# Graph attention layer: normalised node features, per-destination edge softmax, weighted sums

A Trainium2 kernel in Tile, and a series of changes to it. Each change is traced through the code, then its result is given.

Edges are cut into groups of 511, four groups to a quad and up to four quads to a super, and each group's destinations lie in a window of nodes. Indirect DMAs gather source rows into the eight quad slots of `ga_all`, `logits` forms attention logits in the PSUM tile `lg`, and `softmax` scans them per super and leaves the weights in `ex_ps`. `sums` weighs the gathered rows and multiplies blocks 1 to 3 by the one-hot `hot` into an `acc` bank; `complete_group` later closes the bank with block 0, whose row 0 carries the previous group's row. `divide` then normalises, adds `x` and stores rows of `out`. Generators stepped by `together` set the order of the code, and Tile adds the semaphores and gives each tile its slot.

## The inputs

The reference program's inputs, by name, type and shape:

~~~text
x: float32 [12500, 128]
src: int32 [200000]
dst: int32 [200000]
edge_attr_64: float32 [200000, 64]
L0_gnn_W_node: float32 [128, 128]
L0_gnn_W_edge: float32 [128, 64]
L0_gnn_a: float32 [4, 96]
~~~

## The kernel

This version passes the check below. Parts that the changes do not touch are left out, as marked.

~~~python
from contextlib import ExitStack
import concourse.bass as bass
import concourse.tile as tile
from concourse import mybir
from concourse.masks import make_identity
from concourse._compat import with_exitstack
F32 = mybir.dt.float32
BF16 = mybir.dt.bfloat16
I32 = mybir.dt.int32
AF = mybir.ActivationFunctionType
OP = mybir.AluOpType
AX = mybir.AxisListType
P = 128
H, HD = 4, 32
HW = HD + 1
D = H * HD
EPS = 1e-5
SLOPE = 0.2
LN2 = 0.6931471805599453
R_CNT, R_SRC, ROW = H * HW, H * HW + 1, H * HW + 5
J = 4
GE = J * P
NE = GE - 1
WIN = 96
SPAN = 92
QG = 4
SBG = 16
PIECES = 3
SIDE = PIECES * H
NODE_T = 9
AT_ONCE = 4
RAW, MORE = 4, 2
QUADS = 8
SETS = max(NODE_T, QG * J)
PAD = 1 << 20
def blocks(total, step):
    return [(i, min(step, total - i)) for i in range(0, total, step)]
# ... lines 38 to 56 left out
):
    nc = tc.nc
    NP = x.shape[0]
    G = dst_rows.shape[0]
    NT = NP // P
    assert NT * P == NP >= N + WIN and x.shape[1] == D == P
    consts = ctx.enter_context(tc.tile_pool(name="consts", bufs=1))
    dram = ctx.enter_context(tc.tile_pool(name="dram", bufs=1, space=bass.MemoryType.DRAM))
    table = dram.tile([NP, ROW], F32, name="table")
    side = dram.tile([NP, SIDE], BF16, name="side")
    ident = consts.tile([P, P], F32, name="ident")
    make_identity(nc, ident)
    eps = consts.tile([P, 1], F32, name="eps")
    nc.vector.memset(eps, EPS)
    part = consts.tile([P, 1], F32, name="part")
    nc.gpsimd.iota(part, pattern=[[0, 1]], base=0, channel_multiplier=1,
                   allow_small_or_imprecise_dtypes=True)
    lane = consts.tile([P, WIN], F32, name="lane")
    nc.gpsimd.iota(lane, pattern=[[1, WIN]], base=0, channel_multiplier=0,
                   allow_small_or_imprecise_dtypes=True)
    ones = consts.tile([P, P], F32, name="ones")
    nc.vector.memset(ones, 1.0)
    srci = consts.tile([P, G, J], I32, name="srci")
    slot = consts.tile([P, G, J], F32, name="slot")
    node_at = consts.tile([P, G], F32, name="node_at")
    is_last = consts.tile([P, G, J], BF16, name="is_last")
    base_row = consts.tile([1, G], I32, name="base_row")
    base_side = consts.tile([1, G], I32, name="base_side")
    cont = consts.tile([1, G], F32, name="cont")
    thru = consts.tile([1, G], F32, name="thru")
    flag = consts.tile([1, 1], I32, name="flag")
# ... lines 88 to 93 left out
    ga_all = consts.tile([P, QUADS, QG, J, ROW], F32, name="ga")
    GA, GATHERED = {}, set()
    def gather(q, rows, width, lo, hi):
        g0, m = quads[q]
        ga = GA[q] = ga_all[:, q % QUADS]
        for i in range(lo, hi):
            n = -(-min(E - (g0 + i) * NE + 1, GE) // P)
            if n < J:
                nc.vector.memset(ga[:, i, n:, :], 0.0)
            for j in range(n):
                nc.gpsimd.indirect_dma_start(
                    out=ga[:, i, j, 0:width], out_offset=None, in_=rows,
                    in_offset=bass.IndirectOffsetOnAxis(ap=srci[:, g0 + i, j:j + 1], axis=0))
    def held_gather(q, i, rows, width):
        nc.vector.memset(ga_all[0:1, q % QUADS, i, 0, 0:1], 0.0)
        gather(q, rows, width, i, i + 1)
    def together(*steps):
        steps = list(steps)
        while steps:
            steps = [st for st in steps if next(st, steps) is not steps]
    by_tile = lambda d, t0, T: d.rearrange("(p t) c -> p t c", p=P)[:, t0:t0 + T, :]
    with tc.manual_schedule():
# ... lines 116 to 122 left out
        def gather_early():
            q, i = early.pop(0)
            held_gather(q, i, x, D)
        wcat = consts.tile([P, ROW], F32, name="wcat")
        heads_of = lambda t: t[:, 0:H * HW].rearrange("p (h w) -> p h w", w=HW)
        wblk = consts.tile([P, 2 * H], F32, name="wblk")
        with tc.tile_pool(name="prep", bufs=1) as prep, tc.tile_pool(
            name="prep_ps", bufs=1, space=bass.MemoryType.PSUM
        ) as prep_ps:
            wn = prep.tile([P, D], F32, name="wn")
            nc.scalar.dma_start(wn, w_node)
            we = prep.tile([P, P], F32, name="we")
            nc.scalar.dma_start(we, w_edge2)
            ab = prep.tile([P, 3, H], F32, name="ab")
# ... lines 137 to 140 left out
            ws_ps = prep_ps.tile([P, 2, H], F32, name="ws_ps")
            nc.tensor.matmul(ws_ps, wn, ab[:, 0:2, :], start=True, stop=True)
            we_ps = prep_ps.tile([P, H], F32, name="we_ps")
# ... lines 144 to 150 left out
        def statistics(pool, rows, T):
            assert nc.vector.BN_STATS_DIM == 6
            stats = pool.tile([P, SETS, 6], F32, name="stats")
# ... lines 154 to 158 left out
            both = pool.tile([P, SETS, 2], F32, name="both")
            nc.vector.tensor_tensor(both[:, :T, :], two[:, :, 0, 1:3], two[:, :, 1, 1:3], op=OP.add)
            apart = pool.tile([P, SETS], F32, name="apart")
# ... lines 162 to 165 left out
            rstd = pool.tile([P, SETS], F32, name="rstd")
            nc.scalar.activation(rstd[:, :T], apart[:, :T], AF.Sqrt, bias=eps, scale=1 / D)
            nc.vector.reciprocal(rstd[:, :T], rstd[:, :T])
            shift = pool.tile([P, SETS], F32, name="shift")
# ... lines 170 to 172 left out
        def scaled(to, rows, T, rstd, shift):
            for t in range(T):
                nc.scalar.activation(to[:, t, :], rows[:, t, :], AF.Relu,
                                     bias=shift[:, t:t + 1], scale=rstd[:, t:t + 1])
                if t % 3 == 2 or t == T - 1:
                    yield
        RAWS = {}
        def gathered_inputs(q):
            return GA[q][:, :raws(q)].rearrange("p g j r -> p (g j) r")[:, :, 0:D]
        def raw_statistics(pool, q):
            RAWS[q] = yield from statistics(pool, gathered_inputs(q), raws(q) * J)
        def raw_scaled(q):
            rows = gathered_inputs(q)
            yield from scaled(rows, rows, raws(q) * J, *RAWS.pop(q))
        def several(n, *steps):
            k = 0
            for st in steps:
                for _ in st:
                    k += 1
                    if k % n == 0:
                        yield
        def converted(q, psum, turn_pool, copy):
# ... lines 195 to 197 left out
            def turned_over(i):
                hT_ps = psum.tile([P, 512], F32, name="acc")
                hT_ps = hT_ps.rearrange("p (j e) -> p j e", j=J)
                for j in range(J):
                    nc.tensor.transpose(hT_ps[:, j, :], ga[:, i, j, 0:D], ident)
                hT = turn_pool.tile([P, J, P], F32, name="hT_e", bufs=2)
                copy(hT, hT_ps)
                made.append(hT)
            turned_over(0)
            for i in range(m):
# ... lines 208 to 210 left out
                for k in range(J // 2):
                    row_ps = psum.tile([P, 512], F32, name="acc")
# ... lines 213 to 223 left out
        stay = ctx.enter_context(tc.tile_pool(name="stay", bufs=1))
        raw_pool = ctx.enter_context(tc.tile_pool(name="raw", bufs=2))
        load = ctx.enter_context(tc.tile_pool(name="load", bufs=3))
        EA, DB, PW = {}, {}, {}
        first = stay.tile([1, G], F32, name="first")
        last = stay.tile([1, G], F32, name="last")
        def fetch_edges(q):
            g0, m = quads[q]
            ea = EA[q] = load.tile([P, QG, 2, P], F32, name="ea")
            nc.sync.dma_start(ea[:, :m], edge_t[:, g0:g0 + m])
            db = DB[q] = load.tile([WIN, QG, GE], I32, name="db", bufs=2)
            nc.sync.dma_start(db[:, :m, :], dst.rearrange("(g e) -> g e", e=GE)[g0:g0 + m]
                              .unsqueeze(0).to_broadcast([WIN, m, GE]))
        with tc.tile_pool(name="node", bufs=2) as node, tc.tile_pool(
            name="node_ps", bufs=2, space=bass.MemoryType.PSUM
        ) as node_ps, tc.tile_pool(name="index", bufs=1) as index, tc.tile_pool(
            name="index_ps", bufs=1, space=bass.MemoryType.PSUM
        ) as index_ps:
            di = index.tile([P, G, J], I32, name="di")
            ends_i = index.tile([1, 2, G], I32, name="ends_i")
# ... lines 244 to 246 left out
            def indexed():
                own = index.tile([1, G], F32, name="own")
# ... lines 249 to 262 left out
                for k, of in enumerate((first, last)):
                    w = index_ps.tile([P, G], F32, name=f"wide{k}")
# ... lines 265 to 283 left out
            XT, HN, MV = {}, {}, {}
            tgt = node.tile([P, NT, H], F32, name="tgt", bufs=1)
            def load_nodes(b):
                if b < len(sets):
                    t0, T = sets[b]
                    XT[b] = node.tile([P, NODE_T, D], F32, name="xt", bufs=5)
                    nc.sync.dma_start(XT[b][:, :T, :], by_tile(x, t0, T))
            def node_statistics(b):
                if b < len(sets):
                    MV[b] = yield from statistics(node, XT[b], sets[b][1])
            def node_scaled(b):
                if b < len(sets):
                    HN[b] = node.tile([P, NODE_T, D], F32, name="hn", bufs=2)
                    yield from scaled(HN[b], XT.pop(b), sets[b][1], *MV.pop(b))
            waiting = []
            def turn_nodes(b, t1, m, row):
                hT_ps = node_ps.tile([P, 512], F32, name="hT_ps")
                hT_ps = hT_ps[:, 0:3 * P].rearrange("p (t e) -> p t e", e=P)
                for t in range(m):
                    nc.tensor.transpose(hT_ps[:, t, :], HN[b][:, t1 + t, :], ident)
                hT = node.tile([P, 3, P], F32, name="hT")
                nc.vector.tensor_copy(hT[:, :m, :], hT_ps[:, :m, :])
                waiting.append((b, t1, m, hT, row))
            def node_values():
                b, t1, m, hT, row = waiting.pop(0)
                row_ps = node_ps.tile([P, 512], F32, name="row_ps")
                row_ps = row_ps[:, 0:3 * 160].rearrange("p (t r) -> p t r", r=160)
# ... lines 311 to 321 left out
            def pieces():
                tp = node.tile([P, NT, PIECES, H], BF16, name="tp", bufs=1)
                for k in range(PIECES):
                    nc.vector.tensor_copy(tp[:, :, k, :], tgt)
                    if k < PIECES - 1:
                        nc.vector.tensor_tensor(tgt, tgt, tp[:, :, k, :], op=OP.subtract)
                nc.sync.dma_start(side.rearrange("(p t) c -> p (t c)", p=P),
                                  tp.rearrange("p t k h -> p (t k h)"))
# ... lines 330 to 336 left out
            for b, (t0, T) in enumerate(sets):
# ... lines 338 to 340 left out
                row = node.tile([P, NODE_T, ROW], F32, name="row")
                later = node_statistics(b + 2)
                soon = node_scaled(b + 1)
                for t1, m in blocks(T, 3):
                    turn_nodes(b, t1, m, row)
                    if len(waiting) > 1:
                        node_values()
                    next(later, None)
# ... lines 349 to 352 left out
                    if 4 <= b < 8:
                        next(index_steps, None)
                    if b >= len(sets) - 5:
                        next(norm_raw, None)
                together(later, soon)
            assert not early
            node_values()
            pieces()
            together(index_steps)
            together(norm_raw)
    per = SBG // QG
    ends = [2, 2], [3, 3, 2, 2, 2, 2]
    amid = max(nq - sum(ends[0]) - sum(ends[1]), 0)
    supers = []
    for m in ends[0] + [n for _, n in blocks(amid, per)] + ends[1]:
        q0 = sum(supers[-1]) if supers else 0
        supers += [(q0, min(m, nq - q0))] if q0 < nq else []
    of_quad = {q: s for s, (q0, m) in enumerate(supers) for q in range(q0, q0 + m)}
    assert sorted(of_quad) == list(range(nq))
    with tc.tile_pool(name="work", bufs=2) as work, \
            tc.tile_pool(name="turned", bufs=1) as turned, \
            tc.tile_pool(name="ps", bufs=1, space=bass.MemoryType.PSUM) as ps:
        XW, LG, AT, U, DR = {}, {}, {}, {}, {}
        const_ps = ps.tile([P, WIN + G + QG * H], F32, name="const_ps")
        lane_ps, node_ps = const_ps[:, 0:WIN], const_ps[:, WIN:WIN + G]
        share_ps = const_ps[0:WIN, WIN + G:].rearrange("p (g h) -> p g h", h=H)
        nc.vector.tensor_copy(lane_ps, lane)
        nc.vector.tensor_copy(node_ps, node_at)
        tops = consts.tile([1, H, len(supers) + 1], F32, name="tops")
        nc.vector.memset(tops, 0.0)
        def groups(s):
            q0, m = supers[s]
            g0 = quads[q0][0]
            return g0, quads[q0 + m - 1][0] + quads[q0 + m - 1][1] - g0
        U8 = mybir.dt.uint8
        def windows(of, size, g, n):
            return nc.values_load_multi_w_load_instructions(
                of[0:1, g:g + n], engines=[mybir.EngineType.SP], min_val=0, max_val=(N - 1) * size,
                skip_runtime_bounds_check_because="a destination's row, and that is a node")[1]
        as_bytes = lambda d: d.bitcast(U8)
        rows_at = lambda d, at, size, rows=SPAN: as_bytes(d.rearrange("n c -> (n c)"))[
            bass.ds(at, rows * size)].rearrange("(n c) -> n c", c=size)
        moved = lambda q: WIN if q >= nq - 2 else SPAN
        def fetch_windows(q):
            g0, m = quads[q]
            pw = PW[q] = load.tile([SPAN, QG, SIDE], BF16, name="pw")
            xw = XW[q] = work.tile([WIN, QG, D], F32, name="xw", bufs=8)
            at = windows(base_side, 2 * SIDE, g0, m)
            for i in range(m):
                nc.sync.dma_start(as_bytes(pw[:, i, :]), rows_at(side, at[i], 2 * SIDE))
            at = windows(base_row, 4 * D, g0, m)
            for i in range(m):
                nc.sync.dma_start(as_bytes(xw[0:moved(q), i, :]), rows_at(x, at[i], 4 * D, moved(q)))
        def fetch(q):
            if q not in EA:
                fetch_edges(q)
            fetch_windows(q)
            if q not in GATHERED:
                GATHERED.add(q)
                gather(q, table, ROW, raws(q), quads[q][1])
        def fetch_rows(s):
            g0, m = groups(s)
            dr = DR[s] = turned.tile([SBG * H, NE + 2], I32, name="dr", bufs=2)
            nc.sync.dma_start(dr[0:H * m, :],
                              dst_rows[g0:g0 + m, :].unsqueeze(0).to_broadcast([H, m, NE + 2]))
        def open_logits(q):
            if q == supers[of_quad[q]][0]:
                fetch_rows(of_quad[q])
            if q + 2 < nq:
                fetch(q + 2)
            AT[q] = work.tile([SPAN, QG, GE], BF16, name="at")
            LG[q] = ps.tile([P, QG, J, PIECES, H], F32, name="lg")
        def logits(q, i):
            g0, m = quads[q]
            if i >= m:
                return
            ea, db, at, lg = EA[q], DB[q], AT[q], LG[q]
            sw = PW[q][:, i, :]
            nc.vector.tensor_tensor(
                at[:, i, :], node_ps[0:SPAN, g0 + i:g0 + i + 1].to_broadcast([SPAN, GE]),
                db[0:SPAN, i, :],
                op=OP.is_equal)
            for w in range(2):
                for j in (2 * w, 2 * w + 1):
                    nc.tensor.matmul(lg[:, i, j].rearrange("p k h -> p (k h)"),
                                     at[:, i, j * P:(j + 1) * P], sw,
                                     start=i + j == 0, stop=False, skip_group_check=True)
                nc.tensor.matmul(lg[:, i, 2 * w:2 * w + 2, 0, :], ea[:, i, w, :], wblk,
                                 start=False, stop=True, skip_group_check=True)
        def add_sources(q):
            s = of_quad[q]
            g0, m = quads[q]
            s0, sm = groups(s)
            if s not in U:
                U[s] = turned.tile([P, J, SBG * H], F32, name="U", bufs=2)
            u = U[s][:, :, 0:sm * H].rearrange("p j (h g) -> p g j h", h=H)[:, g0 - s0:g0 - s0 + m]
            st = work.tile([P, QG, J, H], F32, name="st")
            nc.vector.tensor_reduce(st[:, :m], LG[q][:, :m].rearrange("p g j k h -> p g j h k"),
                                    AX.X, OP.add)
            nc.vector.tensor_tensor(u, st[:, :m], GA[q][:, :m, :, R_SRC:R_SRC + H], op=OP.add)
            for kept in (EA, DB, PW, AT, LG):
                del kept[q]
        class acc_pool:
            @staticmethod
            def tile(shape, dtype, name):
                return ps.tile(shape, dtype, name=name, bufs=3)
        XS = {}
        def run_on(n):
            unread = ps.tile([P, QG, J, PIECES, H], F32, name="lg")
            unread = unread.rearrange("p i j k h -> p (i j k h)")[:, 0:P]
            for _ in range(n):
                nc.tensor.matmul(unread, ident, ones, start=True, stop=True)
        def softmax(s):
            g0, m = groups(s)
            R = m * H
            dr = DR.pop(s)
            kp = turned.tile([SBG * H, GE + 1], F32, name="kp")
            nc.vector.tensor_tensor(kp[:R, 1:GE], dr[:R, 1:NE + 1], dr[:R, 0:NE], op=OP.is_equal)
            nc.vector.memset(kp[:R, GE:GE + 1], 0.0)
            same, same_next = kp[:R, 1:GE], kp[:R, 2:GE + 1]
            flush()
            u = U.pop(s)
            t_ps = ps.tile([SBG * H, GE], F32, name="t_ps")
            for j in range(J):
                nc.tensor.transpose(t_ps[:R, j * P:(j + 1) * P], u[:, j, :R], ident)
            low = turned.tile([P, NE], F32, name="low")
# ... lines 479 to 482 left out
            run = turned.tile([SBG * H, GE], F32, name="run")
            nc.vector.memset(run[:R, 0:1], 0.0)
            run_e = run[:R, 1:GE]
            nc.vector.tensor_tensor_scan(run_e, same, att, initial=0.0, op0=OP.mult, op1=OP.max)
            nc.scalar.copy(low[:R], att)
            ex_ps = ps.tile([P, 2 * J * SBG * H], F32, name="ex_ps", bufs=2)
            other = ex_ps[:, J * SBG * H:]
            row_ps = other[0:1, 0:R]
            nc.tensor.matmul(row_ps, run[:R, GE - 1:GE], ident[:R, :R], start=True, stop=True)
            yield
            ends = turned.tile([1, H, SBG + 1], F32, name="ends")
            nc.vector.tensor_copy(ends[:, :, 0], tops[:, :, s])
            for h in range(H):
                nc.vector.tensor_tensor_scan(ends[:, h, 1:m + 1], thru[:, g0:g0 + m],
                                             row_ps[:, h * m:(h + 1) * m], initial=tops[:, h, s:s + 1],
                                             op0=OP.mult, op1=OP.max)
            nc.vector.tensor_copy(tops[:, :, s + 1], ends[:, :, m])
            into = turned.tile([1, SBG * H], F32, name="into")
            nc.vector.tensor_tensor(into[:, :R].rearrange("o (h g) -> o h g", h=H), ends[:, :, 0:m],
                                    cont[:, g0:g0 + m].unsqueeze(1).to_broadcast([1, H, m]), op=OP.mult)
            col_ps = other[0:R, 0:1]
            nc.tensor.matmul(col_ps, into[:, :R], ones[0:1, 0:1], start=True, stop=True)
            if s == len(supers) - 1:
                run_on(8)
            yield
            col = turned.tile([SBG * H, 1], F32, name="col")
            nc.vector.tensor_copy(col[:R], col_ps)
            nc.vector.tensor_tensor_scan(att, same, att, initial=col[:R], op0=OP.mult, op1=OP.max)
            top = att
            nc.vector.tensor_tensor_scan(top[:, ::-1], same_next[:, ::-1], att[:, ::-1],
                                         initial=0.0, op0=OP.mult, op1=OP.max)
            ex = turned.tile([SBG * H, GE], F32, name="ex")
# ... lines 515 to 517 left out
            fac = turned.tile([SBG * H, 1], F32, name="fac")
# ... lines 519 to 521 left out
            diag = turned.tile([SBG * H, SBG * H], F32, name="diag")
            nc.vector.tensor_scalar(diag[:R, :R], ident[:R, :R], fac[:R], None, op0=OP.mult)
            yield
            for j in range(J):
                nc.tensor.transpose(ex_ps[:, j * SBG * H:j * SBG * H + R], ex[:R, j * P:(j + 1) * P],
                                    ident[:R, :R])
            other = acc_pool.tile([P, 512], F32, name="acc")
            fac_ps = other[:, 0:R]
            nc.tensor.matmul(fac_ps, ones[:R, :], diag[:R, :R], start=True, stop=True)
            facs = turned.tile([P, SBG * H], F32, name="facs", bufs=2)
            nc.scalar.copy(facs[:, :R], fac_ps)
            top_ps = other[:, 512 - J * SBG * H:].rearrange("p (j r) -> p j r", j=J)[:, :, 0:R]
            for j in range(J):
                nc.tensor.transpose(top_ps[:, j, :], run[:R, j * P:(j + 1) * P], ident[:R, :R])
            if s == len(supers) - 1:
                run_on(1)
            xs = turned.tile([P, J, SBG * (H + 1)], F32, name="xs", bufs=2)
            nc.vector.memset(xs[:, :, 0:m], 1.0)
            nc.scalar.copy(xs[:, :, m:m + R], top_ps)
            XS[s] = ex_ps[:, 0:J * SBG * H].rearrange("p (j r) -> p j r", j=J), xs, facs
            yield
        begun = []
        state = {}
        def complete():
            division = state.pop("division", None)
            if begun:
                complete_group(*begun.pop())
            if division:
                divide(*division)
        def complete_group(q, i, ga, hot, pt, acc, fc):
            g0, m = quads[q]
            g = g0 + i
            if g:
                before = state["before"]
                nc.vector.tensor_tensor(
                    ga[0:1, i, 0, 0:H * HW].rearrange("p (h w) -> p h w", w=HW),
                    before[WIN:WIN + 1, 0:H * HW].rearrange("p (h w) -> p h w", w=HW),
                    fc.unsqueeze(2).to_broadcast([1, H, HW]), op=OP.mult)
                nc.scalar.copy(ga[0:1, i, 0, R_CNT:R_CNT + 1], before[WIN:WIN + 1, R_CNT:R_CNT + 1])
            nc.tensor.matmul(acc, hot[:, i, 0, :], ga[:, i, 0, :], start=False, stop=True)
            nc.scalar.copy(pt[:, i, :], acc)
            state["before"] = acc
            parts = {nq - 1: (2, 3), nq - 2: (2,), nq - 3: (3,)}.get(q, ())
            if i + 1 in parts or i == m - 1:
                lo = max([k for k in parts if k <= i], default=0)
                den = work.tile([WIN, QG, H], F32, name="den")[0:moved(q)]
                nc.scalar.activation(den[:, lo:i + 1, :], pt[0:moved(q), lo:i + 1, R_SRC:R_SRC + H],
                                     AF.Exp, scale=-1.0)
                state["division"] = q, pt, den, lo, i + 1
        FREE = 2
        HOT, RES = {}, {}
        def marks(q):
            g0, m = quads[q]
            hot = work.tile([P, QG, J, WIN + 1], F32, name="hot", bufs=3)
            nc.scalar.copy(hot[:, :m, :, WIN], is_last[:, g0:g0 + m, :])
            if q >= nq - FREE:
                for i in range(m):
                    for j in range(J):
                        nc.gpsimd.tensor_scalar(hot[:, i, j, 0:WIN], lane, slot[:, g0 + i, j:j + 1],
                                                None, op0=OP.is_equal)
            return hot
        def sums(q):
            g0, m = quads[q]
            s = of_quad[q]
            s0, sm = groups(s)
            ga = GA.pop(q)
            heads = lambda t: t[:, :, 0:sm * H].rearrange("p j (h g) -> p j h g", h=H)
            ex, xs, facs = XS[s]
            fc = facs[WIN:WIN + 1, 0:sm * H].rearrange("p (h g) -> p h g", h=H)
            pt = work.tile([WIN + 1, QG, ROW], F32, name="pt", bufs=3)
            hot = HOT.pop(q) if q in HOT else marks(q)
            beside = xs[:, :, 0:sm * (H + 1)].rearrange("p j (h g) -> p g j h", g=sm)
            nc.scalar.copy(ga[:, :m, :, R_CNT:R_SRC + H], beside[:, g0 - s0:g0 - s0 + m])
            def weigh(i):
                if i < m:
                    val = ga[:, i, :, 0:H * HW].rearrange("p j (h w) -> p j h w", w=HW)
                    weight = heads(ex)[:, :, :, g0 + i - s0]
                    nc.vector.tensor_tensor(
                        val, val, weight.unsqueeze(3).to_broadcast([P, J, H, HW]), op=OP.mult)
            ahead = 1 if q >= nq - 2 else 0
            for i in range(ahead):
                weigh(i)
            for i in range(m):
                g = g0 + i
                if q == nq - 1 - FREE and i == 1:
                    for k in range(FREE):
                        HOT[nq - FREE + k] = marks(nq - FREE + k)
                weigh(i + ahead)
                if q < nq - FREE:
                    nc.vector.tensor_tensor(
                        hot[:, i, :, 0:WIN], lane_ps.unsqueeze(1).to_broadcast([P, J, WIN]),
                        slot[:, g, :].unsqueeze(2).to_broadcast([P, J, WIN]), op=OP.is_equal)
                acc = ps.tile([P, 512], F32, name="acc", bufs=3)[0:WIN + 1, 0:ROW]
                for j in range(1, J):
                    nc.tensor.matmul(acc, hot[:, i, j, :], ga[:, i, j, :], start=j == 1, stop=False)
                complete()
                begun.append((q, i, ga, hot, pt, acc, fc[:, :, g - s0]))
                yield
        def divide(q, pt, den, lo, hi):
            n, R = hi - lo, moved(q)
            xw = XW[q][0:R, lo:hi]
            pt = pt[0:R, lo:hi]
            den = den[:, lo:hi]
            others = work.tile([WIN, QG], F32, name="others")[0:R]
            nc.vector.tensor_scalar(others[:, :n], pt[:, :, R_CNT], -1.0, float(E),
                                    op0=OP.mult, op1=OP.add)
            nc.vector.tensor_tensor(den, den, others[:, :n].unsqueeze(2).to_broadcast([R, n, H]),
                                    op=OP.mult)
            val = pt[:, :, 0:H * HW].rearrange("p g (h w) -> p g h w", w=HW)
            nc.vector.tensor_tensor(den, den, val[:, :, :, HD], op=OP.add)
            nc.vector.reciprocal(share_ps[0:R, :n, :], den)
            if not lo:
                RES[q] = work.tile([WIN, QG, D], F32, name="res")[0:R]
            res = RES[q][:, lo:hi]
            nc.vector.tensor_tensor(
                res[:, :n, :].rearrange("p g (h d) -> p g h d", d=HD), val[:, :, :, 0:HD],
                share_ps[0:R, :n, :].unsqueeze(3).to_broadcast([R, n, H, HD]), op=OP.mult)
            add = nc.gpsimd if q == nq - 2 or q == nq - 3 and lo else nc.vector
            add.tensor_tensor(res[:, :n, :], res[:, :n, :], xw, op=OP.add)
            at = windows(base_row, 4 * D, quads[q][0] + lo, n)
            for i in range(n):
                nc.sync.dma_start(rows_at(out, at[i], 4 * D, R), as_bytes(res[:, i, :]))
        def all_logits(q):
            flush()
            open_logits(q)
            for i in range(QG):
                logits(q, i)
                yield
            state["logits"] = q
        def flush():
            if "logits" in state:
                add_sources(state.pop("logits"))
        def late(q, copy=nc.scalar.copy):
            return [converted(q, acc_pool, work, copy)]
        def normed(q):
            return several(2, raw_statistics(raw_pool, q), raw_scaled(q))
        def checked():
            bad = turned.tile([1, 2, G], F32, name="bad")
            nc.vector.tensor_tensor(bad[:, 0, :], last, first, op=OP.subtract)
            yield
            nc.vector.tensor_scalar(bad[:, 0, :], bad[:, 0, :], float(SPAN - 1), None, op0=OP.is_gt)
            yield
            nc.vector.tensor_tensor(bad[:, 1, 1:G], first[:, 1:G], first[:, 0:G - 1],
                                    op=OP.subtract)
            yield
            nc.vector.tensor_scalar(bad[:, 1, 1:G], bad[:, 1, 1:G], float(SPAN), None, op0=OP.is_gt)
            nc.vector.tensor_scalar(bad[:, 1, 0:1], first[:, G - 1:G], float(N - SPAN), None,
                                    op0=OP.is_lt)
            yield
            fell = turned.tile([P, -(-G // P)], F32, name="fell")
            nc.vector.memset(fell, 0.0)
            for k, (g0, n) in enumerate(blocks(G, P)):
                rows = turned.tile([P, NE + 1], I32, name="rows")
                nc.scalar.dma_start(rows[:n], dst_rows[g0:g0 + n, 0:NE + 1])
                yield
                falls = turned.tile([P, NE], F32, name="low")
# ... lines 678 to 680 left out
            fell_ps = acc_pool.tile([P, 512], F32, name="acc")[0:1, 0:fell.shape[1]]
            nc.tensor.matmul(fell_ps, ones[:, 0:1], fell, start=True, stop=True)
            worst = turned.tile([1, 3], F32, name="worst")
# ... lines 684 to 686 left out
            yield
            nc.vector.tensor_tensor(worst[:, 2:3], worst[:, 0:1], worst[:, 1:2], op=OP.add)
            nc.vector.tensor_scalar(worst[:, 2:3], worst[:, 2:3], 0.5, None, op0=OP.is_gt)
            nc.vector.tensor_copy(flag, worst[:, 2:3])
            yield
        with tc.manual_schedule():
            for q in range(min(2, nq)):
                fetch(q)
            on_vector = nc.vector.tensor_copy
            assert supers[0] == (0, 2) and supers[1] == (2, 2)
            held = [(q, i) for q in range(raw, min(QUADS, nq)) for i in range(raws(q), quads[q][1])]
            GATHERED.update(range(raw, QUADS))
            def some(*numbers):
                for n in numbers:
                    for _ in range(min(n, len(held))):
                        held_gather(*held.pop(0), table, ROW)
                    yield
            together(some(2, 0, 1, 0, 1), *late(0, on_vector), normed(1))
            together(some(1, 0, 1, 0, 1), *late(1, on_vector), all_logits(0), normed(2))
            together(some(0, 0, 1), all_logits(1), raw_statistics(raw_pool, 3))
            check_steps = checked()
            for s, (q0, m) in enumerate(supers):
                ahead = list(range(q0 + m, sum(supers[s + 1]))) if s + 1 < len(supers) else []
                now, ahead = ahead[:1], ahead[1:]
                beside = [sums(q0 - 1)] if s not in (0, 2) else [] if s else late(2) + [raw_scaled(3)]
                beside += late(raw) if s == 1 else []
                if s == len(supers) - 1:
                    for _ in range(2):
                        next(beside[0])
                if not s:
                    beside.insert(0, some(1, 1, 1, 1, 1, len(held)))
                together(*beside, *map(all_logits, now), softmax(s))
                assert not held
                for k in range(m if s == 1 else m - 1):
                    now, ahead = ahead[:1], ahead[1:]
                    together(sums(q0 + k), *map(all_logits, now), *([] if s else [normed(raw)]))
                    if s > 4:
                        next(check_steps, None)
                if s < 2:
                    complete()
                for a in ahead:
                    together(all_logits(a))
                if not s:
                    together(*late(3))
            flush()
            together(check_steps)
            last_sums = sums(nq - 1)
            next(last_sums)
            redo = nc.values_load(flag[0:1, 0:1], min_val=0, max_val=1)
            together(last_sums)
            complete()
            complete()
    with tc.If(redo > 0):
        tile_any_order(tc, x, src, dst, edge_t, table, side, wblk, ident, part, out, by_tile, E)
@with_exitstack
def tile_any_order(ctx, tc, x, src, dst, edge_t, table, side, wblk, ident, part, out, by_tile, E):
    nc = tc.nc
    NP, EP = x.shape[0], src.shape[0]
    NT = NP // P
    pool = ctx.enter_context(tc.tile_pool(name="any", bufs=1))
    psum = ctx.enter_context(tc.tile_pool(name="any_ps", bufs=1, space=bass.MemoryType.PSUM))
    dram = ctx.enter_context(tc.tile_pool(name="any_dram", bufs=1, space=bass.MemoryType.DRAM))
    states = dram.tile([NP + P, ROW], F32, name="states")
    zero = pool.tile([P, 9, ROW], F32, name="zero")
# ... lines 751 to 754 left out
    trash = pool.tile([P, 1], F32, name="trash")
    nc.vector.tensor_scalar(trash, part, float(NP), None, op0=OP.add)
    mid = pool.tile([P, 1], F32, name="mid")
    nc.vector.memset(mid, 63.0 * LN2)
    power = pool.tile([P, 1], F32, name="power")
    nc.scalar.activation(power, part, AF.Exp, bias=mid, scale=-LN2)
    bound = pool.tile([P, 1], F32, name="bound")
    nc.vector.tensor_scalar(bound, power, 2.5, None, op0=OP.mult)
    pairs = edge_t.rearrange("k g w p -> k (g w) p")
    src_c = src.rearrange("(c p o) -> c p o", p=P, o=1)
    dst_c = dst.rearrange("(c p o) -> c p o", p=P, o=1)
    with tc.For_i(0, EP // (2 * P), 1) as pair:
        eT = pool.tile([P, 1, P], F32, name="any_eT")
        nc.sync.dma_start(eT, pairs[:, bass.ds(pair, 1), :])
        lg = psum.tile([P, 2, H], F32, name="any_lg")
        nc.tensor.matmul(lg, eT[:, 0, :], wblk, start=True, stop=True)
        for c in range(2):
            si = pool.tile([P, 1], I32, name="any_si")
            di = pool.tile([P, 1], I32, name="any_di")
            nc.sync.dma_start(si, src_c[bass.ds(pair * 2 + c, 1)].rearrange("c p o -> (c p) o"))
            nc.sync.dma_start(di, dst_c[bass.ds(pair * 2 + c, 1)].rearrange("c p o -> (c p) o"))
            dfl = pool.tile([P, 1], F32, name="any_df")
            nc.vector.tensor_scalar(dfl, di, float(NP - 1), None, op0=OP.min)
            nc.vector.tensor_copy(di, dfl)
            ga = pool.tile([P, ROW], F32, name="any_ga")
            tg = pool.tile([P, SIDE], BF16, name="any_tg")
            st = pool.tile([P, ROW], F32, name="any_st")
# ... lines 782 to 786 left out
            dT = psum.tile([P, P], F32, name="any_dT")
            nc.tensor.transpose(dT, dfl.to_broadcast([P, P]), ident)
            same = pool.tile([P, P], F32, name="any_same")
            nc.vector.tensor_tensor(same, dT, dfl.to_broadcast([P, P]), op=OP.is_equal)
            att = pool.tile([P, H], F32, name="any_att")
# ... lines 792 to 796 left out
            aT = psum.tile([P, H, P], F32, name="any_aT")
            for h in range(H):
                nc.tensor.transpose(aT[:, h, :], att[:, h:h + 1].to_broadcast([P, P]), ident)
            masked = pool.tile([P, H, P], F32, name="any_masked")
            nc.vector.tensor_tensor(masked, aT, same.unsqueeze(1).to_broadcast([P, H, P]), op=OP.mult)
            top = pool.tile([P, H], F32, name="any_top")
# ... lines 803 to 805 left out
            ex = pool.tile([P, 2, H], F32, name="any_ex")
# ... lines 807 to 813 left out
            sums = psum.tile([P, ROW], F32, name="any_sums")
# ... lines 815 to 820 left out
            late = pool.tile([P, 2], F32, name="any_late")
# ... lines 822 to 824 left out
            ati = pool.tile([P, 1], I32, name="any_ati")
# ... lines 826 to 829 left out
    for t0, T in blocks(NT, 9):
        tab = pool.tile([P, 9, ROW], F32, name="any_tab")
        nc.sync.dma_start(tab[:, :T, :], by_tile(states[0:NP], t0, T))
        xt = pool.tile([P, 9, D], F32, name="any_xt")
        nc.sync.dma_start(xt[:, :T, :], by_tile(x, t0, T))
        others = pool.tile([P, 9], F32, name="any_others")
        nc.vector.tensor_scalar(others[:, :T], tab[:, :T, R_CNT], -1.0, float(E),
                                op0=OP.mult, op1=OP.add)
        den = pool.tile([P, 9, H], F32, name="any_den")
# ... lines 839 to 844 left out
        res = pool.tile([P, 9, D], F32, name="any_res")
# ... lines 846 to 850 left out
_INS = ['x', 'src', 'dst', 'edge_attr_64', 'L0_gnn_W_node', 'L0_gnn_W_edge', 'L0_gnn_a']
def laid_out(x, src, dst, edge, w_node, w_edge, a):
    import numpy as np
    N, E = x.shape[0], src.shape[0]
    G = -(-E // NE)
    NP = -(-(N + WIN) // P) * P
    fill = G * NE - E
    def grouped(v, pad):
        v = np.concatenate([v, np.full((fill, *v.shape[1:]), pad, v.dtype)])
        v = v.reshape(G, NE, *v.shape[1:])
        return np.concatenate([np.full((G, 1, *v.shape[2:]), pad, v.dtype), v], 1)
# ... lines 862 to 887 left out
def kernel(**inputs):
# ... lines 889 to 895 left out
    for name, v in laid_out(*[_np.asarray(inputs[n]) for n in _INS]).items():
        v = _np.ascontiguousarray(v)
        arrays[f"in_{name}_dram"] = v
        args.append(nc.dram_tensor(f"in_{name}_dram", v.shape, _mybir.dt.from_np(v.dtype), kind="ExternalInput").ap())
    N, E = inputs["x"].shape[0], inputs["src"].shape[0]
    args.append(nc.dram_tensor("out_0_dram", arrays["in_x_dram"].shape, _mybir.dt.float32, kind="ExternalOutput").ap())
# ... lines 902 to 906 left out
~~~

## The check

Each version is built for the chip and then run in the instruction-level simulator with its race detector on. The run must end, and the outputs must be finite and agree with the reference within bounds. A version can fail by a data race (a PSUM bank conflict among them), a semaphore race, a deadlock, NaN or inf, wrong values, a read of memory that it has not written, or a refusal by the build. The simulator fills memory that was never written with NaN and refuses most reads of bytes that still belong to an earlier tile. Tile gives a tile its slot at its first write; tiles of one tag take their slots in the order in which the code first writes them, while other ready work may be reordered; a deadlock over slots is found when the kernel is built.

## Change 1, to the kernel above

This one passes the check and is taken as given; some later changes start from it.

~~~diff
--- before.py
+++ after.py
@@ -540,13 +540,15 @@
             nc.scalar.copy(xs[:, :, m:m + R], top_ps)
             XS[s] = ex_ps[:, 0:J * SBG * H].rearrange("p (j r) -> p j r", j=J), xs, facs
             yield
-        begun = []
+        begun, divisions = [], []
         state = {}
-        def complete():
-            division = state.pop("division", None)
-            if begun:
-                complete_group(*begun.pop())
-            if division:
+        under_way = lambda q: 2 if supers[3][0] <= q < nq - 2 else 1
+        def complete(left=0):
+            due = list(divisions)
+            divisions.clear()
+            while len(begun) > left:
+                complete_group(*begun.pop(0))
+            for division in due:
                 divide(*division)
         def complete_group(q, i, ga, hot, pt, acc, fc):
             g0, m = quads[q]
@@ -567,7 +569,7 @@
                 den = work.tile([WIN, QG, H], F32, name="den")[0:moved(q)]
                 nc.scalar.activation(den[:, lo:i + 1, :], pt[0:moved(q), lo:i + 1, R_SRC:R_SRC + H],
                                      AF.Exp, scale=-1.0)
-                state["division"] = q, pt, den, lo, i + 1
+                divisions.append((q, pt, den, lo, i + 1))
         FREE = 2
         HOT, RES = {}, {}
         def marks(q):
~~~

## Change 2, to the kernel above

~~~diff
--- before.py
+++ after.py
@@ -710,18 +710,27 @@
                 now, ahead = ahead[:1], ahead[1:]
                 beside = [sums(q0 - 1)] if s not in (0, 2) else [] if s else late(2) + [raw_scaled(3)]
                 beside += late(raw) if s == 1 else []
+                turned_stage = softmax(s)
                 if s == len(supers) - 1:
+                    next(turned_stage)
+                    redo = nc.values_load(flag[0:1, 0:1], min_val=0, max_val=1)
                     for _ in range(2):
                         next(beside[0])
+                    state["held"] = True
                 if not s:
                     beside.insert(0, some(1, 1, 1, 1, 1, len(held)))
-                together(*beside, *map(all_logits, now), softmax(s))
+                if s == len(supers) - 1:
+                    together(turned_stage, *beside)
+                else:
+                    together(*beside, *map(all_logits, now), turned_stage)
                 assert not held
                 for k in range(m if s == 1 else m - 1):
                     now, ahead = ahead[:1], ahead[1:]
                     together(sums(q0 + k), *map(all_logits, now), *([] if s else [normed(raw)]))
                     if s > 4:
                         next(check_steps, None)
+                if s == len(supers) - 2:
+                    together(check_steps)
                 if s < 2:
                     complete()
                 for a in ahead:
@@ -729,10 +738,7 @@
                 if not s:
                     together(*late(3))
             flush()
-            together(check_steps)
             last_sums = sums(nq - 1)
-            next(last_sums)
-            redo = nc.values_load(flag[0:1, 0:1], min_val=0, max_val=1)
             together(last_sums)
             complete()
             complete()
~~~

The change moves `together(check_steps)` to the trip of the last super but one, loads `redo` during the last super, and there puts the first step of `softmax` ahead of `sums`. Two things are to be checked: whether the slots of `acc`, `lg`, `ex_ps` and `low` come free in the new order of first writes, and whether `flag` has its final value when `values_load` reads it.

`low` has one slot, shared with `falls`. `checked` is stepped only after the trip's `softmax` has been drained, it is exhausted by `together(check_steps)` at the latest, and `next(turned_stage)` comes a trip later, so these uses follow one another. `flush()` in that first step reads the last quad's `lg` before `run_on` writes the tag's one slot; `now` is empty there, so no logits are left to open. `ex_ps` has two slots: super s - 2's was last read by `sums(q0 - 1)` in the trip before, so super s takes it while s - 1's is still read. `acc` has three: `begun` and `state["before"]` keep two, and `fell_ps`, each new group and `other` take the third in turn, as each `complete()` frees the older one.

`nc.vector.tensor_copy(flag, worst[:, 2:3])` belongs to the last step of `checked`, which is finished by trip `len(supers) - 2` at the latest. `values_load` stands in the next trip, so Tile makes it wait for that write. Everything the write needs comes earlier in the code, so `redo` holds the final value.

Verdict: it passes the check.

Result: the version passed the check.

## Change 3, on top of change 1

~~~diff
--- before.py
+++ after.py
@@ -557,12 +557,12 @@
                 before = state["before"]
                 nc.vector.tensor_tensor(
                     ga[0:1, i, 0, 0:H * HW].rearrange("p (h w) -> p h w", w=HW),
-                    before[WIN:WIN + 1, 0:H * HW].rearrange("p (h w) -> p h w", w=HW),
+                    before[:, 0:H * HW].rearrange("p (h w) -> p h w", w=HW),
                     fc.unsqueeze(2).to_broadcast([1, H, HW]), op=OP.mult)
-                nc.scalar.copy(ga[0:1, i, 0, R_CNT:R_CNT + 1], before[WIN:WIN + 1, R_CNT:R_CNT + 1])
+                nc.scalar.copy(ga[0:1, i, 0, R_CNT:R_CNT + 1], before[:, R_CNT:R_CNT + 1])
             nc.tensor.matmul(acc, hot[:, i, 0, :], ga[:, i, 0, :], start=False, stop=True)
             nc.scalar.copy(pt[:, i, :], acc)
-            state["before"] = acc
+            state["before"] = pt[WIN:WIN + 1, i, :]
             parts = {nq - 1: (2, 3), nq - 2: (2,), nq - 3: (3,)}.get(q, ())
             if i + 1 in parts or i == m - 1:
                 lo = max([k for k in parts if k <= i], default=0)
@@ -613,10 +613,13 @@
                     nc.vector.tensor_tensor(
                         hot[:, i, :, 0:WIN], lane_ps.unsqueeze(1).to_broadcast([P, J, WIN]),
                         slot[:, g, :].unsqueeze(2).to_broadcast([P, J, WIN]), op=OP.is_equal)
-                acc = ps.tile([P, 512], F32, name="acc", bufs=3)[0:WIN + 1, 0:ROW]
+                half = i % 2 * (under_way(q) - 1)
+                if not half:
+                    bank = acc_pool.tile([P, 512], F32, name="acc")
+                acc = bank[0:WIN + 1, half * 256:half * 256 + ROW]
                 for j in range(1, J):
                     nc.tensor.matmul(acc, hot[:, i, j, :], ga[:, i, j, :], start=j == 1, stop=False)
-                complete()
+                complete(under_way(q) - 1)
                 begun.append((q, i, ga, hot, pt, acc, fc[:, :, g - s0]))
                 yield
         def divide(q, pt, den, lo, hi):
~~~

The change carries the previous group's row from `pt` instead of `acc`, leaves two groups begun in the middle quads, and puts such pairs in halves of one `bank`. Two things are to be checked: whether a `start=j == 1` matmul in one half preserves accumulation of a group open in the other, and whether `gather` refills a `ga_all` slot only after `complete_group` has finished with it.

`half` is `i % 2` in the middle quads, so groups 0 and 1 share one 2 KiB `bank`. Group 1's `start=j == 1` matmul is issued while group 0 sits in `begun`. The Trainium skill's PSUM page says such a start clears the written bits of the whole bank on its quadrants, so group 0's `start=False` closing matmul overwrites blocks 1 to 3.

In supers of four, `all_logits(q)` steps after `sums(q - 5)`, whose first `complete(1)` leaves group 3 of quad q - 6 open; `fetch(q + 2)` then refills that slot, modulo 8. Both faults spoil values, but the build stops earlier, on a slot.

At `i == 1` of quad nq - 3, `begun` holds (nq - 4, 3) and (nq - 3, 0), and `marks` precedes `complete(1)`. The three `hot` slots belong to nq - 4, nq - 3 and nq - 2. The `nc.scalar.copy` and `nc.gpsimd.tensor_scalar` for nq - 1 wait for nq - 4's closing matmul; that needs the carried count's `nc.scalar.copy`, which `tc.manual_schedule()` keeps in code order, behind the waiting copy on ScalarE's strict FIFO. Nothing moves.

Verdict: it deadlocks.

Result: the version deadlocked.

~~~text
DeadlockException: Deadlock detected!
Tile hot_20386 (needed by I-20388, InstTensorScalarPtr from kernel.py::582) is waiting for a slot of tag 'hot' (without tag= or offset=, a tile's tag is its name) of pool 'work' (bufs=3); all of that tag's slots are held by hot_20256, hot_20355, hot_20368.
If the tiles on a line above must be live at the same time, raise bufs= for their tag or give some of them another tag.
  line 907, in kernel: with _tile.TileContext(nc) as tc:
~~~

## Change 4, to the kernel above

~~~diff
--- before.py
+++ after.py
@@ -555,12 +555,12 @@
                 before = state["before"]
                 nc.vector.tensor_tensor(
                     ga[0:1, i, 0, 0:H * HW].rearrange("p (h w) -> p h w", w=HW),
-                    before[WIN:WIN + 1, 0:H * HW].rearrange("p (h w) -> p h w", w=HW),
+                    before[:, 0:H * HW].rearrange("p (h w) -> p h w", w=HW),
                     fc.unsqueeze(2).to_broadcast([1, H, HW]), op=OP.mult)
-                nc.scalar.copy(ga[0:1, i, 0, R_CNT:R_CNT + 1], before[WIN:WIN + 1, R_CNT:R_CNT + 1])
+                nc.scalar.copy(ga[0:1, i, 0, R_CNT:R_CNT + 1], before[:, R_CNT:R_CNT + 1])
             nc.tensor.matmul(acc, hot[:, i, 0, :], ga[:, i, 0, :], start=False, stop=True)
             nc.scalar.copy(pt[:, i, :], acc)
-            state["before"] = acc
+            state["before"] = pt[WIN:WIN + 1, i, :]
             parts = {nq - 1: (2, 3), nq - 2: (2,), nq - 3: (3,)}.get(q, ())
             if i + 1 in parts or i == m - 1:
                 lo = max([k for k in parts if k <= i], default=0)
~~~

The change has `complete_group` take the previous group's carried row from partition `WIN` of `pt` in SBUF instead of from `acc` in PSUM. Two things are to be checked: whether the `pt` row is written, and its slot still held, when the next group reads it across a quad boundary, and whether the vector multiply's two SBUF inputs, `before` and `fc`, start in the same quadrant.

`nc.scalar.copy(pt[:, i, :], acc)` writes all 97 partitions and all `ROW` columns of group i, row `WIN` and column `R_CNT` among them. `state["before"]` is set on the next line, and its readers stand in the next `complete_group` call, so Tile sees a write followed by its reads. At a boundary, group 0 of quad q + 1 reads quad q's `pt`. That tag has three slots, and the slot is wanted again at the first write of quad q + 3, in a `complete_group` call two quads later. `divide` of quad q reads the same tile after the carried row in the same `complete()` or, after the extra `complete()` of the first two supers, one call before it, so the row adds at most one group to the tile's lifetime.

`WIN` is 96, so `before` starts at partition 96, and `fc` is cut from `facs[WIN:WIN + 1, ...]`, which starts there too. The Trainium skill's VectorE page asks that two SBUF inputs start in one quadrant; partitions 96 to 127 are one. The output at partition 0 of `ga` is no input, and the count's `nc.scalar.copy` has a single input. The carried fp32 values are those of `acc`.

Verdict: it passes the check.

Result: the version passed the check.

## Change 5, on top of change 1

~~~diff
--- before.py
+++ after.py
@@ -378,6 +378,8 @@
         share_ps = const_ps[0:WIN, WIN + G:].rearrange("p (g h) -> p g h", h=H)
         nc.vector.tensor_copy(lane_ps, lane)
         nc.vector.tensor_copy(node_ps, node_at)
+        lg_all = ps.tile([P, 512], F32, name="lg_all")
+        ex_all = ps.tile([P, 2, J * SBG * H], F32, name="ex_all")
         tops = consts.tile([1, H, len(supers) + 1], F32, name="tops")
         nc.vector.memset(tops, 0.0)
         def groups(s):
@@ -407,7 +409,8 @@
             if q not in EA:
                 fetch_edges(q)
             fetch_windows(q)
-            if q not in GATHERED:
+        def gather_table(q):
+            if q < nq and q not in GATHERED:
                 GATHERED.add(q)
                 gather(q, table, ROW, raws(q), quads[q][1])
         def fetch_rows(s):
@@ -421,7 +424,8 @@
             if q + 2 < nq:
                 fetch(q + 2)
             AT[q] = work.tile([SPAN, QG, GE], BF16, name="at")
-            LG[q] = ps.tile([P, QG, J, PIECES, H], F32, name="lg")
+            LG[q] = lg_all[:, 0:QG * J * PIECES * H].rearrange(
+                "p (i j k h) -> p i j k h", i=QG, j=J, k=PIECES)
         def logits(q, i):
             g0, m = quads[q]
             if i >= m:
@@ -455,11 +459,10 @@
         class acc_pool:
             @staticmethod
             def tile(shape, dtype, name):
-                return ps.tile(shape, dtype, name=name, bufs=3)
+                return ps.tile(shape, dtype, name=name, bufs=4)
         XS = {}
         def run_on(n):
-            unread = ps.tile([P, QG, J, PIECES, H], F32, name="lg")
-            unread = unread.rearrange("p i j k h -> p (i j k h)")[:, 0:P]
+            unread = lg_all[:, 0:P]
             for _ in range(n):
                 nc.tensor.matmul(unread, ident, ones, start=True, stop=True)
         def softmax(s):
@@ -485,9 +488,8 @@
             run_e = run[:R, 1:GE]
             nc.vector.tensor_tensor_scan(run_e, same, att, initial=0.0, op0=OP.mult, op1=OP.max)
             nc.scalar.copy(low[:R], att)
-            ex_ps = ps.tile([P, 2 * J * SBG * H], F32, name="ex_ps", bufs=2)
-            other = ex_ps[:, J * SBG * H:]
-            row_ps = other[0:1, 0:R]
+            ex_ps = ex_all[:, s % 2]
+            row_ps = lg_all[0:1, 512 - SBG * H:512 - SBG * H + R]
             nc.tensor.matmul(row_ps, run[:R, GE - 1:GE], ident[:R, :R], start=True, stop=True)
             yield
             ends = turned.tile([1, H, SBG + 1], F32, name="ends")
@@ -500,7 +502,7 @@
             into = turned.tile([1, SBG * H], F32, name="into")
             nc.vector.tensor_tensor(into[:, :R].rearrange("o (h g) -> o h g", h=H), ends[:, :, 0:m],
                                     cont[:, g0:g0 + m].unsqueeze(1).to_broadcast([1, H, m]), op=OP.mult)
-            col_ps = other[0:R, 0:1]
+            col_ps = lg_all[0:R, 511 - SBG * H:512 - SBG * H]
             nc.tensor.matmul(col_ps, into[:, :R], ones[0:1, 0:1], start=True, stop=True)
             if s == len(supers) - 1:
                 run_on(8)
@@ -542,7 +544,7 @@
             yield
         begun, divisions = [], []
         state = {}
-        under_way = lambda q: 2 if supers[3][0] <= q < nq - 2 else 1
+        under_way = lambda q: 2 if supers[3][0] <= q < nq - 4 else 1
         def complete(left=0):
             due = list(divisions)
             divisions.clear()
@@ -557,12 +559,12 @@
                 before = state["before"]
                 nc.vector.tensor_tensor(
                     ga[0:1, i, 0, 0:H * HW].rearrange("p (h w) -> p h w", w=HW),
-                    before[WIN:WIN + 1, 0:H * HW].rearrange("p (h w) -> p h w", w=HW),
+                    before[:, 0:H * HW].rearrange("p (h w) -> p h w", w=HW),
                     fc.unsqueeze(2).to_broadcast([1, H, HW]), op=OP.mult)
-                nc.scalar.copy(ga[0:1, i, 0, R_CNT:R_CNT + 1], before[WIN:WIN + 1, R_CNT:R_CNT + 1])
+                nc.scalar.copy(ga[0:1, i, 0, R_CNT:R_CNT + 1], before[:, R_CNT:R_CNT + 1])
             nc.tensor.matmul(acc, hot[:, i, 0, :], ga[:, i, 0, :], start=False, stop=True)
             nc.scalar.copy(pt[:, i, :], acc)
-            state["before"] = acc
+            state["before"] = pt[WIN:WIN + 1, i, :]
             parts = {nq - 1: (2, 3), nq - 2: (2,), nq - 3: (3,)}.get(q, ())
             if i + 1 in parts or i == m - 1:
                 lo = max([k for k in parts if k <= i], default=0)
@@ -582,11 +584,19 @@
                         nc.gpsimd.tensor_scalar(hot[:, i, j, 0:WIN], lane, slot[:, g0 + i, j:j + 1],
                                                 None, op0=OP.is_equal)
             return hot
+        def tops_beside(q):
+            g0, m = quads[q]
+            s = of_quad[q]
+            s0, sm = groups(s)
+            xs = XS[s][1][:, :, 0:sm * (H + 1)].rearrange("p j (h g) -> p g j h", g=sm)
+            nc.scalar.copy(GA[q][:, :m, :, R_CNT:R_SRC + H], xs[:, g0 - s0:g0 - s0 + m])
+            BESIDE.add(q)
+        BESIDE = set()
         def sums(q):
             g0, m = quads[q]
             s = of_quad[q]
             s0, sm = groups(s)
-            ga = GA.pop(q)
+            ga = GA[q]
             heads = lambda t: t[:, :, 0:sm * H].rearrange("p j (h g) -> p j h g", h=H)
             ex, xs, facs = XS[s]
             fc = facs[WIN:WIN + 1, 0:sm * H].rearrange("p (h g) -> p h g", h=H)
@@ -613,10 +623,10 @@
                     nc.vector.tensor_tensor(
                         hot[:, i, :, 0:WIN], lane_ps.unsqueeze(1).to_broadcast([P, J, WIN]),
                         slot[:, g, :].unsqueeze(2).to_broadcast([P, J, WIN]), op=OP.is_equal)
-                acc = ps.tile([P, 512], F32, name="acc", bufs=3)[0:WIN + 1, 0:ROW]
+                acc = acc_pool.tile([P, 512], F32, name="acc")[0:WIN + 1, 0:ROW]
                 for j in range(1, J):
                     nc.tensor.matmul(acc, hot[:, i, j, :], ga[:, i, j, :], start=j == 1, stop=False)
-                complete()
+                complete(under_way(q) - 1)
                 begun.append((q, i, ga, hot, pt, acc, fc[:, :, g - s0]))
                 yield
         def divide(q, pt, den, lo, hi):
@@ -647,6 +657,8 @@
             flush()
             open_logits(q)
             for i in range(QG):
+                if i == 1:
+                    gather_table(q + 2)
                 logits(q, i)
                 yield
             state["logits"] = q
~~~

The change replaces the `lg` and `ex_ps` tiles by fixed `lg_all` and `ex_all`, gives `acc` four slots, carries rows from `pt`, leaves two groups begun in middle quads, and delays table gathers to `gather_table`. Two things are to be checked: whether `row_ps` and `col_ps` matmuls preserve the logits in `lg_all`, and whether each gather into `ga_all` follows `complete_group`'s last use of that slot.

Logits occupy columns 0 to 191 of `lg_all` (4·4·3·4), `col_ps` column 447 and `row_ps` columns from 448, so no bytes overlap. A `start=True` matmul into either clears written bits of the bank, not data. Each `logits(q, i)` call issues its blocks and the `ea` matmuls that add to them without a yield, and TensorE's writes land in issue order, so `softmax` steps fall between finished calls. The next call's blocks meet clear bits and overwrite, as they must. `run_on` writes columns 0 to 127 only after `flush()` has read the last logits.

In later supers of four, `together` steps `sums(q - 5)` ahead of `all_logits(q)`. Its group 0 leaves at most group 3 of quad q - 6 in `begun`; its group 1 closes it. Only then does `all_logits(q)` reach `i == 1` and `gather_table(q + 2)`, which refills that slot modulo 8; smaller supers step a later `sums` there.

Two begun groups with a new one or `other` fit four `acc` slots. From nq - 4 no group is left over, so `marks` at nq - 3 finds its third `hot` slot free.

Verdict: it passes the check.

Result: the version passed the check.

## Change 6, on top of change 1

~~~diff
--- before.py
+++ after.py
@@ -557,12 +557,12 @@
                 before = state["before"]
                 nc.vector.tensor_tensor(
                     ga[0:1, i, 0, 0:H * HW].rearrange("p (h w) -> p h w", w=HW),
-                    before[WIN:WIN + 1, 0:H * HW].rearrange("p (h w) -> p h w", w=HW),
+                    before[:, 0:H * HW].rearrange("p (h w) -> p h w", w=HW),
                     fc.unsqueeze(2).to_broadcast([1, H, HW]), op=OP.mult)
-                nc.scalar.copy(ga[0:1, i, 0, R_CNT:R_CNT + 1], before[WIN:WIN + 1, R_CNT:R_CNT + 1])
+                nc.scalar.copy(ga[0:1, i, 0, R_CNT:R_CNT + 1], before[:, R_CNT:R_CNT + 1])
             nc.tensor.matmul(acc, hot[:, i, 0, :], ga[:, i, 0, :], start=False, stop=True)
             nc.scalar.copy(pt[:, i, :], acc)
-            state["before"] = acc
+            state["before"] = pt[WIN:WIN + 1, i, :]
             parts = {nq - 1: (2, 3), nq - 2: (2,), nq - 3: (3,)}.get(q, ())
             if i + 1 in parts or i == m - 1:
                 lo = max([k for k in parts if k <= i], default=0)
@@ -613,10 +613,12 @@
                     nc.vector.tensor_tensor(
                         hot[:, i, :, 0:WIN], lane_ps.unsqueeze(1).to_broadcast([P, J, WIN]),
                         slot[:, g, :].unsqueeze(2).to_broadcast([P, J, WIN]), op=OP.is_equal)
-                acc = ps.tile([P, 512], F32, name="acc", bufs=3)[0:WIN + 1, 0:ROW]
+                if i % 2 == 0:
+                    bank = ps.tile([P, 512], F32, name="acc", bufs=3)
+                acc = bank[0:WIN + 1, i % 2 * 256:i % 2 * 256 + ROW]
                 for j in range(1, J):
                     nc.tensor.matmul(acc, hot[:, i, j, :], ga[:, i, j, :], start=j == 1, stop=False)
-                complete()
+                complete(under_way(q) - 1)
                 begun.append((q, i, ga, hot, pt, acc, fc[:, :, g - s0]))
                 yield
         def divide(q, pt, den, lo, hi):
~~~

The change carries the previous group's row from `pt`, leaves two groups begun where `under_way` says so, and places each even and odd group in halves of one `bank`. Two things are to be checked: whether `gather` refills a `ga_all` slot only after `complete_group` has finished with it, and whether a group still open in one half keeps accumulating after a `start` matmul in the other.

`ga_all` has eight slots, so `gather` for q + 2 refills that of quad q - 6. In supers of four, `all_logits(q)` steps after `sums(q - 5)` and opens with `fetch(q + 2)`. The first `complete(1)` of that `sums` leaves group 3 of quad q - 6 in `begun`, so the refill precedes its read.

Groups 0 and 1 lie at columns 0 and 256 of one 2 KiB `bank`. Group 1's start clears the written bits of the whole bank on its quadrants, so group 0's `start=False` closing matmul overwrites blocks 1 to 3. Both faults spoil values; the build stops first.

`sums(nq - 3)` reaches `i == 1` with (nq - 4, 3) and (nq - 3, 0) begun, and calls `marks` before `complete(1)`. The three `hot` slots serve nq - 4, nq - 3 and nq - 2. The writes for nq - 1, an `nc.scalar.copy` and `nc.gpsimd.tensor_scalar`, wait for nq - 4's closing matmul. That needs the carried count's `nc.scalar.copy`, which `tc.manual_schedule()` keeps in code order, behind the waiting copy on ScalarE, a strict FIFO. The circle is closed.

Verdict: it deadlocks.

Result: the version deadlocked.

~~~text
DeadlockException: Deadlock detected!
Tile hot_20370 (needed by I-20372, InstTensorScalarPtr from kernel.py::582) is waiting for a slot of tag 'hot' (without tag= or offset=, a tile's tag is its name) of pool 'work' (bufs=3); all of that tag's slots are held by hot_20240, hot_20339, hot_20352.
If the tiles on a line above must be live at the same time, raise bufs= for their tag or give some of them another tag.
  line 906, in kernel: with _tile.TileContext(nc) as tc:
~~~

## Change 7, on top of change 5

~~~diff
--- before.py
+++ after.py
@@ -409,8 +409,7 @@
             if q not in EA:
                 fetch_edges(q)
             fetch_windows(q)
-        def gather_table(q):
-            if q < nq and q not in GATHERED:
+            if q not in GATHERED:
                 GATHERED.add(q)
                 gather(q, table, ROW, raws(q), quads[q][1])
         def fetch_rows(s):
@@ -544,7 +543,7 @@
             yield
         begun, divisions = [], []
         state = {}
-        under_way = lambda q: 2 if supers[3][0] <= q < nq - 4 else 1
+        under_way = lambda q: 2 if supers[3][0] <= q < nq - 2 else 1
         def complete(left=0):
             due = list(divisions)
             divisions.clear()
@@ -584,19 +583,11 @@
                         nc.gpsimd.tensor_scalar(hot[:, i, j, 0:WIN], lane, slot[:, g0 + i, j:j + 1],
                                                 None, op0=OP.is_equal)
             return hot
-        def tops_beside(q):
-            g0, m = quads[q]
-            s = of_quad[q]
-            s0, sm = groups(s)
-            xs = XS[s][1][:, :, 0:sm * (H + 1)].rearrange("p j (h g) -> p g j h", g=sm)
-            nc.scalar.copy(GA[q][:, :m, :, R_CNT:R_SRC + H], xs[:, g0 - s0:g0 - s0 + m])
-            BESIDE.add(q)
-        BESIDE = set()
         def sums(q):
             g0, m = quads[q]
             s = of_quad[q]
             s0, sm = groups(s)
-            ga = GA[q]
+            ga = GA.pop(q)
             heads = lambda t: t[:, :, 0:sm * H].rearrange("p j (h g) -> p j h g", h=H)
             ex, xs, facs = XS[s]
             fc = facs[WIN:WIN + 1, 0:sm * H].rearrange("p (h g) -> p h g", h=H)
@@ -657,8 +648,6 @@
             flush()
             open_logits(q)
             for i in range(QG):
-                if i == 1:
-                    gather_table(q + 2)
                 logits(q, i)
                 yield
             state["logits"] = q
~~~

The change moves the table gather back into `fetch`, extends two groups under way to `nq - 2`, restores `GA.pop(q)`, and removes the unused `tops_beside`. Two things are to be checked: whether the four `acc` slots suffice for the begun groups and `softmax` through the added quads, and whether the gather of `q + 2` into `ga_all` follows every `complete_group` access to the quad held there.

Each group takes a whole `acc` tile, and the carried row comes from `pt`. With two under way, `begun` keeps two slots, and a new group or the `other` of `softmax` takes a third, so four slots suffice through nq - 3.

`fetch(q + 2)` now gathers in the first step of `all_logits(q)`, into quad q - 6's slot modulo 8. In later supers of four, `sums(q - 5)` has then run only group 0, whose `complete(1)` leaves group 3 of quad q - 6 begun, and its closing matmul would read refilled rows. That spoils values, but the build stops before any value exists.

`under_way(nq - 3)` is now 2. At `i == 1`, (nq - 4, 3) and (nq - 3, 0) are begun, and `marks` for nq - 2 and nq - 1 precedes `complete(1)`. The three `hot` slots belong to nq - 4, nq - 3 and nq - 2. The `nc.scalar.copy` and `nc.gpsimd.tensor_scalar` for nq - 1 wait for nq - 4's closing matmul; that waits for the carried count's `nc.scalar.copy`, which `tc.manual_schedule()` keeps in code order, behind the waiting copy on ScalarE's strict FIFO. No slot comes free.

Verdict: it deadlocks.

Result: the version deadlocked.

~~~text
DeadlockException: Deadlock detected!
Tile hot_20437 (needed by I-20439, InstTensorScalarPtr from kernel.py::583) is waiting for a slot of tag 'hot' (without tag= or offset=, a tile's tag is its name) of pool 'work' (bufs=3); all of that tag's slots are held by hot_20306, hot_20406, hot_20419.
If the tiles on a line above must be live at the same time, raise bufs= for their tag or give some of them another tag.
  line 905, in kernel: with _tile.TileContext(nc) as tc:
~~~
